# Deeper weight staging, with the hidden-layer rows and the index scratch moved into existing buffers, and the index computation split in two

A Trainium2 kernel in raw Bass, reviewed for correctness before it was run.

## The reference

~~~python
import numpy as np
import jax
import jax.numpy as jnp
def _softmax(x, axis=-1):
    return jax.nn.softmax(x, axis=axis)
def _gelu(x):
    return jax.nn.gelu(x, approximate=True)
def _silu(x):
    return jax.nn.silu(x)
def _sigmoid(x):
    return jax.nn.sigmoid(x)
def _layernorm(x, axis=-1, eps=1e-05):
    m = jnp.mean(x, axis=axis, keepdims=True)
    v = jnp.var(x, axis=axis, keepdims=True)
    return (x - m) / jnp.sqrt(v + eps)
def _scatter_add(tgt, idx, src, axis=0):
    return tgt.at[idx].add(src)
def _segment_sum(src, seg, n):
    return jax.ops.segment_sum(src, seg, n)
kernel_name = 'mk_rec_standalone_d1_rec_r8_72999e'
def setup_inputs(seed: int=0):
    np.random.seed(seed)
    _w = jnp.asarray
    def _rec_inputs():
        import jax
        import jax.numpy as jnp
        _rk = jax.random.key(seed)
        r_ids = jnp.stack([jax.random.randint(jax.random.fold_in(jax.random.fold_in(_rk, 1), 0), (2048,), 449, 999945, jnp.int32), jax.random.randint(jax.random.fold_in(jax.random.fold_in(_rk, 1), 1), (2048,), 18, 999839, jnp.int32), jax.random.randint(jax.random.fold_in(jax.random.fold_in(_rk, 1), 2), (2048,), 611, 999903, jnp.int32), jax.random.randint(jax.random.fold_in(jax.random.fold_in(_rk, 1), 3), (2048,), 200, 999716, jnp.int32), jax.random.randint(jax.random.fold_in(jax.random.fold_in(_rk, 1), 4), (2048,), 1, 999701, jnp.int32), jax.random.randint(jax.random.fold_in(jax.random.fold_in(_rk, 1), 5), (2048,), 64, 999919, jnp.int32), jax.random.randint(jax.random.fold_in(jax.random.fold_in(_rk, 1), 6), (2048,), 28, 999409, jnp.int32), jax.random.randint(jax.random.fold_in(jax.random.fold_in(_rk, 1), 7), (2048,), 49, 999881, jnp.int32), jax.random.randint(jax.random.fold_in(jax.random.fold_in(_rk, 1), 8), (2048,), 81, 999921, jnp.int32), jax.random.randint(jax.random.fold_in(jax.random.fold_in(_rk, 1), 9), (2048,), 341, 999959, jnp.int32), jax.random.randint(jax.random.fold_in(jax.random.fold_in(_rk, 1), 10), (2048,), 145, 999885, jnp.int32), jax.random.randint(jax.random.fold_in(jax.random.fold_in(_rk, 1), 11), (2048,), 1564, 999830, jnp.int32), jax.random.randint(jax.random.fold_in(jax.random.fold_in(_rk, 1), 12), (2048,), 427, 999549, jnp.int32), jax.random.randint(jax.random.fold_in(jax.random.fold_in(_rk, 1), 13), (2048,), 331, 999050, jnp.int32), jax.random.randint(jax.random.fold_in(jax.random.fold_in(_rk, 1), 14), (2048,), 3, 999906, jnp.int32), jax.random.randint(jax.random.fold_in(jax.random.fold_in(_rk, 1), 15), (2048,), 62, 999689, jnp.int32), jax.random.randint(jax.random.fold_in(jax.random.fold_in(_rk, 1), 16), (2048,), 30, 999653, jnp.int32), jax.random.randint(jax.random.fold_in(jax.random.fold_in(_rk, 1), 17), (2048,), 574, 999883, jnp.int32), jax.random.randint(jax.random.fold_in(jax.random.fold_in(_rk, 1), 18), (2048,), 275, 999449, jnp.int32), jax.random.randint(jax.random.fold_in(jax.random.fold_in(_rk, 1), 19), (2048,), 6, 999437, jnp.int32), jax.random.randint(jax.random.fold_in(jax.random.fold_in(_rk, 1), 20), (2048,), 171, 999767, jnp.int32), jax.random.randint(jax.random.fold_in(jax.random.fold_in(_rk, 1), 21), (2048,), 782, 999991, jnp.int32), jax.random.randint(jax.random.fold_in(jax.random.fold_in(_rk, 1), 22), (2048,), 11, 999726, jnp.int32), jax.random.randint(jax.random.fold_in(jax.random.fold_in(_rk, 1), 23), (2048,), 276, 999500, jnp.int32), jax.random.randint(jax.random.fold_in(jax.random.fold_in(_rk, 1), 24), (2048,), 29, 999909, jnp.int32), jax.random.randint(jax.random.fold_in(jax.random.fold_in(_rk, 1), 25), (2048,), 42, 124982, jnp.int32)], axis=1)
        return r_ids
    r_ids = _rec_inputs()
    def _L0_rec_setup():
        import jax, jax.numpy as jnp
        import numpy as np
        B, F, E, H = (512, 26, 64, 125000)
        D = F * E
        key = jax.random.key(seed)
        ks = jax.random.split(key, 12)
        s = 0.02
        return {'ids': jax.random.randint(ks[0], (B, F), 0, H), 'emb': jax.random.normal(ks[1], (H, E), jnp.float32) * s, 'cross_w': jax.random.normal(ks[2], (3, D), jnp.float32) * s, 'cross_b': jnp.zeros((3, D), jnp.float32), 'w1': jax.random.normal(ks[3], (D, 1024), jnp.float32) * s, 'b1': jnp.zeros((1024,), jnp.float32), 'w2': jax.random.normal(ks[4], (1024, 512), jnp.float32) * s, 'b2': jnp.zeros((512,), jnp.float32), 'w3': jax.random.normal(ks[5], (512, 256), jnp.float32) * s, 'b3': jnp.zeros((256,), jnp.float32), 'out_w': jax.random.normal(ks[6], (D + 256, 1), jnp.float32) * s, 'out_b': jnp.zeros((), jnp.float32)}
    _L0_rec_all = _L0_rec_setup()
    _L0_rec_in = {k: v for k, v in _L0_rec_all.items() if k in ('emb', 'cross_w', 'cross_b', 'w1', 'b1', 'w2', 'b2', 'w3', 'b3', 'out_w', 'out_b')}
    del _L0_rec_all
    return {'r_ids': r_ids, 'L0_rec_emb': _L0_rec_in['emb'], 'L0_rec_cross_w': _L0_rec_in['cross_w'], 'L0_rec_cross_b': _L0_rec_in['cross_b'], 'L0_rec_w1': _L0_rec_in['w1'], 'L0_rec_b1': _L0_rec_in['b1'], 'L0_rec_w2': _L0_rec_in['w2'], 'L0_rec_b2': _L0_rec_in['b2'], 'L0_rec_w3': _L0_rec_in['w3'], 'L0_rec_b3': _L0_rec_in['b3'], 'L0_rec_out_w': _L0_rec_in['out_w'], 'L0_rec_out_b': _L0_rec_in['out_b']}
def reference(r_ids, L0_rec_emb, L0_rec_cross_w, L0_rec_cross_b, L0_rec_w1, L0_rec_b1, L0_rec_w2, L0_rec_b2, L0_rec_w3, L0_rec_b3, L0_rec_out_w, L0_rec_out_b):
    import jax
    import jax.numpy as jnp
    def _L0_rec_ref(ids, emb, cross_w, cross_b, w1, b1, w2, b2, w3, b3, out_w, out_b):
        import jax, jax.numpy as jnp
        import numpy as np
        B, F, E, H = (512, 26, 64, 125000)
        D = F * E
        x0 = emb[ids].reshape(ids.shape[0], -1)
        x = x0
        for i in range(cross_w.shape[0]):
            s = x @ cross_w[i]
            x = x0 * s[:, None] + cross_b[i] + x
        h = jax.nn.relu(x0 @ w1 + b1)
        h = jax.nn.relu(h @ w2 + b2)
        h = jax.nn.relu(h @ w3 + b3)
        logit = jnp.concatenate([x, h], axis=1) @ out_w + out_b
        return jax.nn.sigmoid(logit)
    y = _L0_rec_ref(r_ids, L0_rec_emb, L0_rec_cross_w, L0_rec_cross_b, L0_rec_w1, L0_rec_b1, L0_rec_w2, L0_rec_b2, L0_rec_w3, L0_rec_b3, L0_rec_out_w, L0_rec_out_b)
    return y
_drawn_inputs = setup_inputs
def setup_inputs(seed=0):
    import zlib
    import numpy as np
    out = dict(_drawn_inputs(seed))
    spreads = {'L0_rec_cross_b': (0.0, 0.8),
     'L0_rec_b1': (0.0, 0.8),
     'L0_rec_b2': (0.0, 0.8),
     'L0_rec_b3': (0.0, 0.494)}
    factors = {'L0_rec_emb': 8.0,
     'L0_rec_cross_w': 8.0,
     'L0_rec_w1': 8.0,
     'L0_rec_w2': 8.0,
     'L0_rec_w3': 8.0}
    for name, (base, spread) in spreads.items():
        noise = np.random.default_rng([zlib.crc32(name.encode()), seed]).standard_normal(out[name].shape)
        drawn = base * np.exp(spread * noise) if base else spread * noise
        out[name] = jnp.asarray(drawn.astype(out[name].dtype))
    for name, factor in factors.items():
        out[name] = (out[name] * factor).astype(out[name].dtype)
    return out
~~~

## The kernel before

This version passed the check below.

~~~python
import concourse.bass as bass
from concourse import mybir
from contextlib import ExitStack
def dcn_ranker_kernel(nc, r_ids, emb, cross_w, cross_b, w1, b1, w2, b2, w3, b3, out_w, out_b, out):
    F32 = mybir.dt.float32
    F32R = mybir.dt.float32r
    I32 = mybir.dt.int32
    ALU = mybir.AluOpType
    ACT = mybir.ActivationFunctionType
    P = 128
    B, F = r_ids.shape
    H, E = emb.shape
    D = F * E
    N1, N2, N3 = w1.shape[1], w2.shape[1], w3.shape[1]
    CROSS = cross_w.shape[0]
    TILES = B // P
    K1, K2, K3 = D // P, N1 // P, N2 // P
    VECS = CROSS + 1
    W1C = N1 + VECS
    FPK = P // E
    GK = 4
    GROUPS = [list(range(k, min(k + GK, K1))) for k in range(0, K1, GK)]
    NG = len(GROUPS)
    NF = [len(g) * FPK for g in GROUPS]
    F0 = [g[0] * FPK for g in GROUPS]
    cut = -(-W1C // 3)
    cut += cut % 2
    PIECES = [(0, cut), (cut, W1C - (W1C - cut) // 2), (W1C - (W1C - cut) // 2, W1C)]
    assert all((b - a) % 2 == 0 and 256 <= b - a <= 512 for a, b in PIECES)
    HB = N1 // P // 2
    assert N1 % P == 0 and N2 == 4 * P and N3 <= 512 and NG % 2 == 0 and HB * P <= 512
    STAGE = N1
    W2K, W3K = STAGE // N2, STAGE // N3
    LOADS = [("w1", k, 1) for k in range(K1)]
    LOADS += [("w2", k, W2K) for k in range(0, K2, W2K)]
    LOADS += [("w3", k, W3K) for k in range(0, K3, W3K)]
    SLOTS = 2
    W1_SPLIT, W2_SPLIT, W3_SPLIT = K1, K1 + K2 // W2K, len(LOADS)
    ctx = ExitStack()
    with ctx:
        def sb(name, shape, dt=F32):
            return ctx.enter_context(nc.sbuf_tensor(name, shape, dt))
        def pb(name):
            return ctx.enter_context(nc.psum_tensor(name, [P, 512], F32))
        def sem(name):
            return ctx.enter_context(nc.semaphore(name))
        w1_hi, w1_lo = sb("w1_hi", [P, K1, W1C], F32R), sb("w1_lo", [P, K1, W1C], F32R)
        w2_hi, w2_lo = sb("w2_hi", [P, K2, N2], F32R), sb("w2_lo", [P, K2, N2], F32R)
        w3_hi, w3_lo = sb("w3_hi", [P, K3, N3], F32R), sb("w3_lo", [P, K3, N3], F32R)
        stage = sb("stage", [P, SLOTS, STAGE])
        b1_rows, b2_rows, b3_rows = sb("b1_rows", [P, N1]), sb("b2_rows", [P, N2]), sb("b3_rows", [P, N3])
        out_w_rows = sb("out_w_rows", [P, N3])
        out_b_rows = sb("out_b_rows", [P, 1])
        x_raw = sb("x_raw", [P, D])
        xT_hi, xT_lo = sb("xT_hi", [P, K1, P], F32R), sb("xT_lo", [P, K1, P], F32R)
        h1 = sb("h1", [P, N1])
        h1T_hi, h1T_lo = sb("h1T_hi", [P, K2, P], F32R), sb("h1T_lo", [P, K2, P], F32R)
        h2 = sb("h2", [P, N2])
        h2T_hi, h2T_lo = sb("h2T_hi", [P, K3, P], F32R), sb("h2T_lo", [P, K3, P], F32R)
        h3 = sb("h3", [P, N3])
        ids = sb("ids", [P, TILES * F], I32)
        idx = sb("idx", [P, TILES * F], I32)
        tile_idx = sb("tile_idx", [P, F], I32)
        clamped, wrap = h1[:, 0:TILES * F], h1[:, 512:512 + TILES * F]
        VR = (2 * CROSS + 1) * K1
        vec_rows = sb("vec_rows", [VR, P])
        vec_cols = sb("vec_cols", [P, VR])
        identity = sb("identity", [P, P])
        ones = sb("ones", [P, P])
        bias_sums = sb("bias_sums", [P, CROSS, K1])
        products = sb("products", [P, K1])
        partials = sb("partials", [P, CROSS])
        consts = sb("consts", [P, CROSS])
        dots = sb("dots", [P, TILES, VECS])
        h3_dots = sb("h3_dots", [P, TILES])
        scale = sb("scale", [P, TILES])
        term = sb("term", [P, TILES])
        logits = sb("logits", [P, TILES])
        result = sb("result", [P, TILES])
        table = sb("table", [P, 1])
        l1_bank = [pb(f"l1_bank{i}") for i in range(3)]
        l23_bank = pb("l23_bank")
        x_bank = [pb(f"x_bank{i}") for i in range(2)]
        h_bank = [pb(f"h_bank{i}") for i in range(2)]
        ids_loaded = sem("ids_loaded")
        vecs_loaded = sem("vecs_loaded")
        rows_loaded = sem("rows_loaded")
        stage_loaded = [sem(f"stage_loaded{i}") for i in range(SLOTS)]
        hi_split = sem("hi_split")
        weights_split = sem("weights_split")
        identity_set = sem("identity_set")
        ones_set = sem("ones_set")
        vecs_transposed = sem("vecs_transposed")
        vec_cols_ready = sem("vec_cols_ready")
        cross_hi_ready = sem("cross_hi_ready")
        cross_ready = sem("cross_ready")
        partials_ready = sem("partials_ready")
        consts_summed = sem("consts_summed")
        gathered = [sem(f"gathered{g}") for g in range(NG)]
        gather_begun = sem("gather_begun")
        idx_ready = sem("idx_ready")
        x_transposed = sem("x_transposed")
        xT_hi_ready = sem("xT_hi_ready")
        xT_ready = sem("xT_ready")
        l1_done = sem("l1_done")
        h1_ready = sem("h1_ready")
        h1_transposed = sem("h1_transposed")
        h1T_hi_ready = sem("h1T_hi_ready")
        h1T_ready = sem("h1T_ready")
        l2_done = sem("l2_done")
        h2_ready = sem("h2_ready")
        h2_transposed = sem("h2_transposed")
        h2T_hi_ready = sem("h2T_hi_ready")
        h2T_ready = sem("h2T_ready")
        l3_done = sem("l3_done")
        h3_ready = sem("h3_ready")
        h3_read = sem("h3_read")
        chained = sem("chained")
        logits_ready = sem("logits_ready")
        result_ready = sem("result_ready")
        stored = sem("stored")
        block = ctx.enter_context(nc.Block())
        @block.sync
        def _(sync):
            sync.dma_start(ids[:, :], r_ids.rearrange("(p t) f -> p (t f)", p=P)).then_inc(ids_loaded, 16)
            for n, (name, k, m) in enumerate(LOADS):
                if n >= SLOTS:
                    sync.wait_ge(weights_split, n - SLOTS + 1)
                src = {"w1": w1, "w2": w2, "w3": w3}[name][k * P:(k + m) * P, :]
                dst = stage[:, n % SLOTS, :]
                if m > 1:
                    src = src.rearrange("(m p) c -> p m c", m=m)
                    dst = dst.rearrange("p (m c) -> p m c", m=m)
                sync.dma_start(dst, src).then_inc(stage_loaded[n % SLOTS], 16)
            sync.wait_ge(result_ready, 1)
            sync.dma_start(out[:, 0].rearrange("(p t) -> p t", p=P), result[:, :]).then_inc(stored, 16)
            sync.wait_ge(stored, 16)
        @block.gpsimd
        def _(pool):
            pool.memset(identity[:, :], 0.0).then_inc(identity_set, 1)
            pool.wait_ge(identity_set, 1)
            pool.affine_select(out=identity[:, :], in_=identity[:, :], compare_op=ALU.not_equal, fill=1.0,
                               base=0, pattern=[[-1, P]], channel_multiplier=1).then_inc(identity_set, 1)
            pool.memset(ones[:, :], 1.0).then_inc(ones_set, 1)
            with pool.Fori(0, TILES) as t:
                for g in range(NG):
                    pool.wait_ge(idx_ready, NG * t + g + 1)
                    pool.sem_inc(gather_begun, 1)
                    for f in range(F0[g], F0[g] + NF[g]):
                        pool.indirect_dma_start(
                            out=x_raw[:, f * E:(f + 1) * E], out_offset=None, in_=emb,
                            in_offset=bass.IndirectOffsetOnAxis(ap=tile_idx[:, f:f + 1], axis=0),
                        ).then_inc(gathered[g], 16)
        @block.scalar
        def _(act):
            act.dma_start(vec_rows[0:CROSS * K1, :], cross_w.rearrange("v (k p) -> (v k) p", p=P)).then_inc(vecs_loaded, 16)
            act.dma_start(vec_rows[CROSS * K1:VECS * K1, :],
                          out_w[0:D, 0].rearrange("(k p) -> k p", p=P)).then_inc(vecs_loaded, 16)
            act.dma_start(vec_rows[VECS * K1:VR, :], cross_b.rearrange("v (k p) -> (v k) p", p=P)).then_inc(vecs_loaded, 16)
            for rows, src in ((b1_rows, b1), (b2_rows, b2), (b3_rows, b3), (out_b_rows, out_b)):
                act.dma_start(rows[:, :], src.rearrange("(o n) -> o n", o=1).broadcast_to([P, src.shape[0]])).then_inc(rows_loaded, 16)
            act.dma_start(out_w_rows[:, :],
                          out_w[D:D + N3, 0].rearrange("(o n) -> o n", o=1).broadcast_to([P, N3])).then_inc(rows_loaded, 16)
            act.wait_ge(ones_set, 1)
            act.activation(table[:, :], ones[:, 0:1], ACT.Sigmoid)
            def split_hi(n):
                name, k, m = LOADS[n]
                act.wait_ge(stage_loaded[n % SLOTS], 16 * (n // SLOTS + 1))
                dst = {"w1": w1_hi, "w2": w2_hi, "w3": w3_hi}[name][:, k:k + m, 0:STAGE // m]
                src = stage[:, n % SLOTS, :].rearrange("p (m c) -> p m c", m=m)
                act.activation(dst, src, ACT.Copy).then_inc(hi_split, 1)
            def x_hi(t, g):
                act.wait_ge(x_transposed, NG * t + g + 1)
                ks, n = GROUPS[g], len(GROUPS[g])
                act.activation(xT_hi[:, ks[0]:ks[0] + n, :].rearrange("p k b -> p (k b)"),
                               x_bank[g % 2][:, 0:n * P], ACT.Copy).then_inc(xT_hi_ready, 1)
            def h1_hi(t):
                for half in range(2):
                    act.wait_ge(h1_transposed, 2 * t + half + 1)
                    act.activation(h1T_hi[:, half * HB:(half + 1) * HB, :].rearrange("p k b -> p (k b)"),
                                   h_bank[half][:, 0:HB * P], ACT.Relu).then_inc(h1T_hi_ready, 1)
            def h2_hi(t):
                act.wait_ge(h2_transposed, t + 1)
                act.activation(h2T_hi[:, :, :].rearrange("p k b -> p (k b)"), h_bank[0][:, 0:K3 * P],
                               ACT.Relu).then_inc(h2T_hi_ready, 1)
            def step(t, first=False, second=False, last=False):
                for g in range(NG):
                    if first:
                        for k in GROUPS[g]:
                            split_hi(k)
                        if g == 0:
                            x_hi(0, 0)
                    if g < NG - 1:
                        x_hi(t, g + 1)
                    elif first:
                        for n in range(W1_SPLIT, len(LOADS)):
                            split_hi(n)
                        x_hi(t + 1, 0)
                    elif not last:
                        x_hi(t + 1, 0)
                    if g == 0 and not first and not second:
                        h2_hi(t - 2)
                h1_hi(t)
            act.wait_ge(vecs_transposed, 1)
            act.activation(vec_cols[:, :], h_bank[0][:, 0:VR], ACT.Copy).then_inc(vec_cols_ready, 1)
            act.wait_ge(vec_cols_ready, 1)
            act.activation(w1_hi[:, :, N1:W1C], vec_cols[:, 0:VECS * K1].rearrange("p (v k) -> p k v", v=VECS),
                           ACT.Copy).then_inc(cross_hi_ready, 1)
            step(0, first=True)
            step(1, second=True)
            with act.Fori(2, TILES - 1) as t:
                step(t)
            step(TILES - 1, last=True)
            h2_hi(TILES - 2)
            h2_hi(TILES - 1)
            act.wait_ge(logits_ready, 1)
            act.activation(result[:, :], logits[:, :], ACT.Sigmoid).then_inc(result_ready, 1)
        @block.vector
        def _(dve):
            links = [0]
            def link(instruction):
                links[0] += 1
                instruction.then_inc(chained, 1)
                dve.wait_ge(chained, links[0])
            def split_lo(n):
                name, k, m = LOADS[n]
                dve.wait_ge(hi_split, n + 1)
                hi, lo = {"w1": (w1_hi, w1_lo), "w2": (w2_hi, w2_lo), "w3": (w3_hi, w3_lo)}[name]
                src = stage[:, n % SLOTS, :].rearrange("p (m c) -> p m c", m=m)
                dve.tensor_tensor(lo[:, k:k + m, 0:STAGE // m], src, hi[:, k:k + m, 0:STAGE // m].bitcast(F32),
                                  ALU.subtract).then_inc(weights_split, 1)
            def copy_idx(t, g):
                dve.tensor_copy(tile_idx[:, F0[g]:F0[g] + NF[g]], idx[:, bass.ds(t * F + F0[g], NF[g])]).then_inc(idx_ready, 1)
            def x_lo(t, g, next_tile=True):
                dve.wait_ge(xT_hi_ready, NG * t + g + 1)
                ks, n = GROUPS[g], len(GROUPS[g])
                dve.tensor_tensor(xT_lo[:, ks[0]:ks[0] + n, :].rearrange("p k b -> p (k b)"), x_bank[g % 2][:, 0:n * P],
                                  xT_hi[:, ks[0]:ks[0] + n, :].rearrange("p k b -> p (k b)").bitcast(F32),
                                  ALU.subtract).then_inc(xT_ready, 1)
                if next_tile:
                    copy_idx(t + 1, g)
            def relu_lo(bank, cols, hi, lo, done):
                dve.scalar_tensor_tensor(out=lo, in0=bank[:, 0:cols], scalar=0.0, in1=hi.bitcast(F32),
                                         op0=ALU.max, op1=ALU.subtract).then_inc(done, 1)
            def l1_out(t):
                dve.wait_ge(l1_done, t + 1)
                for (a, b), bank in zip(PIECES, l1_bank):
                    e = min(b, N1)
                    last = dve.tensor_tensor(h1[:, a:e], bank[:, 0:e - a], b1_rows[:, a:e], ALU.add)
                a = PIECES[-1][0]
                dve.tensor_copy(dots[:, bass.ds(t, 1), :].rearrange("p t v -> p (t v)"),
                                l1_bank[-1][:, N1 - a:W1C - a]).then_inc(h1_ready, 1)
            def l2_out(t):
                dve.wait_ge(l2_done, t + 1)
                dve.tensor_tensor(h2[:, :], l23_bank[:, 0:N2], b2_rows[:, :], ALU.add).then_inc(h2_ready, 1)
            def l3_out(t):
                dve.wait_ge(l3_done, t + 1)
                dve.tensor_tensor(h3[:, :], l23_bank[:, 0:N3], b3_rows[:, :], ALU.add).then_inc(h3_ready, 1)
                dve.wait_ge(h3_ready, t + 1)
                dve.scalar_tensor_tensor(out=h3[:, :], in0=h3[:, :], scalar=0.0, in1=out_w_rows[:, :], op0=ALU.max,
                                         op1=ALU.mult, accum_out=h3_dots[:, bass.ds(t, 1)]).then_inc(h3_read, 1)
            def h1_lo(t):
                for half in range(2):
                    dve.wait_ge(h1T_hi_ready, 2 * t + half + 1)
                    part = slice(half * HB, (half + 1) * HB)
                    relu_lo(h_bank[half], HB * P, h1T_hi[:, part, :].rearrange("p k b -> p (k b)"),
                            h1T_lo[:, part, :].rearrange("p k b -> p (k b)"), h1T_ready)
            def h2_lo(t):
                dve.wait_ge(h2T_hi_ready, t + 1)
                relu_lo(h_bank[0], K3 * P, h2T_hi[:, :, :].rearrange("p k b -> p (k b)"),
                        h2T_lo[:, :, :].rearrange("p k b -> p (k b)"), h2T_ready)
            def cross_consts():
                b = vec_cols[:, VECS * K1:VR].rearrange("p (v k) -> p v k", v=CROSS)
                link(dve.tensor_copy(bias_sums[:, 0, :], b[:, 0, :]))
                for i in range(1, CROSS):
                    link(dve.tensor_tensor(bias_sums[:, i, :], bias_sums[:, i - 1, :], b[:, i, :], ALU.add))
                for i in range(CROSS):
                    link(dve.tensor_tensor_reduce(out=products[:, :], in0=bias_sums[:, i, :],
                                                  in1=vec_cols[:, (i + 1) * K1:(i + 2) * K1], scale=1.0, scalar=0.0,
                                                  op0=ALU.mult, op1=ALU.add, accum_out=partials[:, i:i + 1]))
                dve.tensor_copy(products[:, 0:1], partials[:, 0:1]).then_inc(partials_ready, 1)
                dve.wait_ge(consts_summed, 1)
                link(dve.tensor_copy(consts[:, :], h_bank[1][:, 0:CROSS]))
            def step(t, first=False, second=False, before_last=False, last=False):
                for g in range(NG):
                    if first:
                        for k in GROUPS[g]:
                            split_lo(k)
                        if g == 0:
                            x_lo(0, 0)
                    if g < NG - 1:
                        x_lo(t, g + 1, next_tile=not last)
                    elif first:
                        for n in range(W1_SPLIT, len(LOADS)):
                            split_lo(n)
                        x_lo(t + 1, 0)
                    elif not last:
                        x_lo(t + 1, 0, next_tile=not before_last)
                    if g == 0 and not first and not second:
                        h2_lo(t - 2)
                    if g == 1 and not first and not second:
                        l3_out(t - 2)
                l1_out(t)
                if not first:
                    l2_out(t - 1)
                h1_lo(t)
            dve.wait_ge(ids_loaded, 16)
            link(dve.tensor_scalar(clamped, ids[:, :], float(-H), float(H - 1), ALU.max, ALU.min))
            link(dve.tensor_scalar(wrap, clamped, 0.0, float(H), ALU.is_lt, ALU.mult))
            link(dve.tensor_tensor(idx[:, :], clamped, wrap, ALU.add))
            for g in range(NG):
                copy_idx(0, g)
            dve.wait_ge(cross_hi_ready, 1)
            dve.tensor_tensor(w1_lo[:, :, N1:W1C], vec_cols[:, 0:VECS * K1].rearrange("p (v k) -> p k v", v=VECS),
                              w1_hi[:, :, N1:W1C].bitcast(F32), ALU.subtract).then_inc(cross_ready, 1)
            cross_consts()
            dve.wait_ge(rows_loaded, 5 * 16)
            step(0, first=True)
            step(1, second=True)
            T = TILES - 1
            with dve.Fori(2, T - 1) as t:
                step(t)
            step(T - 1, before_last=True)
            step(T, last=True)
            h2_lo(T - 1)
            l3_out(T - 1)
            l2_out(T)
            h2_lo(T)
            l3_out(T)
            link(dve.tensor_scalar(scale[:, :], dots[:, :, 0], 1.0, None, ALU.add))
            for i in range(1, CROSS):
                link(dve.tensor_tensor(term[:, :], scale[:, :], dots[:, :, i], ALU.mult))
                link(dve.scalar_tensor_tensor(out=scale[:, :], in0=term[:, :], scalar=consts[:, i - 1:i], in1=scale[:, :],
                                              op0=ALU.add, op1=ALU.add))
            link(dve.tensor_tensor(term[:, :], scale[:, :], dots[:, :, CROSS], ALU.mult))
            dve.wait_ge(h3_read, TILES)
            link(dve.scalar_tensor_tensor(out=term[:, :], in0=term[:, :], scalar=consts[:, CROSS - 1:CROSS],
                                          in1=h3_dots[:, :], op0=ALU.add, op1=ALU.add))
            dve.tensor_scalar(logits[:, :], term[:, :], out_b_rows[:, 0:1], None, ALU.add).then_inc(logits_ready, 1)
        @block.tensor
        def _(pe):
            def three_passes(bank_of, hi, lo, w_hi, w_lo, k, last_k):
                for n, (x, w) in enumerate(((hi, w_hi), (hi, w_lo), (lo, w_hi))):
                    for bank, a, b in bank_of:
                        done = pe.matmul(bank[:, 0:b - a], x[:, k, :], w[:, k, a:b],
                                         start=(k == 0 and n == 0), stop=(k == last_k and n == 2))
                return done
            def transpose_x(t, g):
                if not (isinstance(t, int) and NG * t + g < 2):
                    pe.wait_ge(xT_ready, NG * t + g - 1)
                pe.wait_ge(gathered[g], 16 * NF[g] * (t + 1))
                for i, k in enumerate(GROUPS[g]):
                    done = pe.transpose(x_bank[g % 2][:, i * P:(i + 1) * P], x_raw[:, k * P:(k + 1) * P], identity[:, :])
                done.then_inc(x_transposed, 1)
            def l1(t, g, first=False):
                if g == 0 and not first:
                    pe.wait_ge(h1_ready, t)
                pe.wait_ge(xT_ready, NG * t + g + 1)
                for k in GROUPS[g]:
                    if first:
                        pe.wait_ge(weights_split, k + 1)
                    done = three_passes([(l1_bank[i], a, b) for i, (a, b) in enumerate(PIECES)],
                                        xT_hi, xT_lo, w1_hi, w1_lo, k, K1 - 1)
                if g == NG - 1:
                    done.then_inc(l1_done, 1)
            def transpose_h1(t):
                pe.wait_ge(h1_ready, t + 1)
                for half in range(2):
                    for i in range(HB):
                        k = half * HB + i
                        done = pe.transpose(h_bank[half][:, i * P:(i + 1) * P], h1[:, k * P:(k + 1) * P], identity[:, :])
                    done.then_inc(h1_transposed, 1)
            def l2(t, first=False, reread=True):
                if first:
                    pe.wait_ge(weights_split, W2_SPLIT)
                if reread:
                    pe.wait_ge(h3_ready, t)
                pe.wait_ge(h1T_ready, 2 * t + 2)
                for k in range(K2):
                    done = three_passes([(l23_bank, 0, N2)], h1T_hi, h1T_lo, w2_hi, w2_lo, k, K2 - 1)
                done.then_inc(l2_done, 1)
            def transpose_h2(t):
                pe.wait_ge(h2_ready, t + 1)
                pe.wait_ge(h1T_ready, 2 * t + 3)
                transpose_h2_now()
            def transpose_h2_now():
                for i in range(K3):
                    done = pe.transpose(h_bank[0][:, i * P:(i + 1) * P], h2[:, i * P:(i + 1) * P], identity[:, :])
                done.then_inc(h2_transposed, 1)
            def l3(t):
                pe.wait_ge(h2T_ready, t + 1)
                for k in range(K3):
                    done = three_passes([(l23_bank, 0, N3)], h2T_hi, h2T_lo, w3_hi, w3_lo, k, K3 - 1)
                done.then_inc(l3_done, 1)
            def step(t, first=False, second=False, last=False):
                for g in range(NG):
                    if first:
                        l1(t, g, first)
                    if g < NG - 1:
                        transpose_x(t, g + 1)
                    elif not last:
                        transpose_x(t + 1, 0)
                    if not first:
                        l1(t, g)
                    if g == 0 and not first and not second:
                        transpose_h2(t - 2)
                    if g == 1 and not first and not second:
                        l3(t - 2)
                if not first:
                    l2(t - 1, first=second, reread=not second)
                transpose_h1(t)
            pe.wait_ge(identity_set, 2)
            pe.wait_ge(vecs_loaded, 3 * 16)
            pe.transpose(h_bank[0][:, 0:VR], vec_rows[:, :], identity[0:VR, 0:VR]).then_inc(vecs_transposed, 1)
            pe.wait_ge(ones_set, 1)
            pe.wait_ge(partials_ready, 1)
            pe.matmul(h_bank[1][:, 0:CROSS], ones[:, :], partials[:, :], start=True, stop=True).then_inc(consts_summed, 1)
            pe.wait_ge(cross_ready, 1)
            transpose_x(0, 0)
            step(0, first=True)
            step(1, second=True)
            with pe.Fori(2, TILES - 1) as t:
                step(t)
            T = TILES - 1
            step(T, last=True)
            transpose_h2(T - 1)
            l3(T - 1)
            l2(T)
            pe.wait_ge(h2_ready, T + 1)
            transpose_h2_now()
            l3(T)
_INS = ["r_ids", "L0_rec_emb", "L0_rec_cross_w", "L0_rec_cross_b", "L0_rec_w1", "L0_rec_b1", "L0_rec_w2", "L0_rec_b2",
        "L0_rec_w3", "L0_rec_b3", "L0_rec_out_w", "L0_rec_out_b"]
def kernel(**inputs):
    import numpy as _np
    import concourse.bacc as _bacc
    from concourse import mybir as _mybir
    from concourse.bass_utils import run_bass_kernel_spmd as _run
    nc = _bacc.Bacc("TRN2", target_bir_lowering=False, num_devices=1)
    arrays, args = {}, []
    for name in _INS:
        a = _np.ascontiguousarray(inputs[name])
        if a.ndim == 0:
            a = a.reshape(1)
        arrays[f"in_{name}"] = a
        args.append(nc.dram_tensor(f"in_{name}", a.shape, _mybir.dt.from_np(a.dtype), kind="ExternalInput").ap())
    rows = inputs["r_ids"].shape[0]
    args.append(nc.dram_tensor("out_0", (rows, 1), _mybir.dt.float32, kind="ExternalOutput").ap())
    dcn_ranker_kernel(nc, *args)
    r = _run(nc, [arrays], core_ids=[0])
    return r.results[0]["out_0"]
~~~

## The change

The weight load pipeline gets four staging slots instead of two, so that more weight DMAs are in flight while ScalarE and VectorE split the rows into high and low parts. To pay for the SBUF, `h1`, `h2` and `h3` become views of stage slots 2 and 3, which are free once all weights are split. The float scratch for the index computation moves into the tail of `x_raw`. The indices of tile 0 are computed first, so its first gather group can start before the remaining indices are ready.

~~~diff
--- before.py
+++ after.py
@@ -33,9 +33,9 @@
     W2K, W3K = STAGE // N2, STAGE // N3
     LOADS = [("w1", k, 1) for k in range(K1)]
     LOADS += [("w2", k, W2K) for k in range(0, K2, W2K)]
     LOADS += [("w3", k, W3K) for k in range(0, K3, W3K)]
-    SLOTS = 2
+    SLOTS = 4
     W1_SPLIT, W2_SPLIT, W3_SPLIT = K1, K1 + K2 // W2K, len(LOADS)
     ctx = ExitStack()
     with ctx:
         def sb(name, shape, dt=F32):
@@ -47,22 +47,21 @@
         w1_hi, w1_lo = sb("w1_hi", [P, K1, W1C], F32R), sb("w1_lo", [P, K1, W1C], F32R)
         w2_hi, w2_lo = sb("w2_hi", [P, K2, N2], F32R), sb("w2_lo", [P, K2, N2], F32R)
         w3_hi, w3_lo = sb("w3_hi", [P, K3, N3], F32R), sb("w3_lo", [P, K3, N3], F32R)
         stage = sb("stage", [P, SLOTS, STAGE])
+        h1, h2, h3 = stage[:, 2, :], stage[:, 3, 0:N2], stage[:, 3, N2:N2 + N3]
         b1_rows, b2_rows, b3_rows = sb("b1_rows", [P, N1]), sb("b2_rows", [P, N2]), sb("b3_rows", [P, N3])
         out_w_rows = sb("out_w_rows", [P, N3])
         out_b_rows = sb("out_b_rows", [P, 1])
         x_raw = sb("x_raw", [P, D])
         xT_hi, xT_lo = sb("xT_hi", [P, K1, P], F32R), sb("xT_lo", [P, K1, P], F32R)
-        h1 = sb("h1", [P, N1])
         h1T_hi, h1T_lo = sb("h1T_hi", [P, K2, P], F32R), sb("h1T_lo", [P, K2, P], F32R)
-        h2 = sb("h2", [P, N2])
         h2T_hi, h2T_lo = sb("h2T_hi", [P, K3, P], F32R), sb("h2T_lo", [P, K3, P], F32R)
-        h3 = sb("h3", [P, N3])
         ids = sb("ids", [P, TILES * F], I32)
         idx = sb("idx", [P, TILES * F], I32)
         tile_idx = sb("tile_idx", [P, F], I32)
-        clamped, wrap = h1[:, 0:TILES * F], h1[:, 512:512 + TILES * F]
+        assert D - 2 * TILES * F >= NF[0] * E
+        clamped, wrap = x_raw[:, D - TILES * F:D], x_raw[:, D - 2 * TILES * F:D - TILES * F]
         VR = (2 * CROSS + 1) * K1
         vec_rows = sb("vec_rows", [VR, P])
         vec_cols = sb("vec_cols", [P, VR])
         identity = sb("identity", [P, P])
@@ -241,9 +240,11 @@
                     copy_idx(t + 1, g)
             def relu_lo(bank, cols, hi, lo, done):
                 dve.scalar_tensor_tensor(out=lo, in0=bank[:, 0:cols], scalar=0.0, in1=hi.bitcast(F32),
                                          op0=ALU.max, op1=ALU.subtract).then_inc(done, 1)
-            def l1_out(t):
+            def l1_out(t, first=False):
+                if first:
+                    dve.wait_ge(weights_split, len(LOADS))
                 dve.wait_ge(l1_done, t + 1)
                 for (a, b), bank in zip(PIECES, l1_bank):
                     e = min(b, N1)
                     last = dve.tensor_tensor(h1[:, a:e], bank[:, 0:e - a], b1_rows[:, a:e], ALU.add)
@@ -299,17 +300,22 @@
                     if g == 0 and not first and not second:
                         h2_lo(t - 2)
                     if g == 1 and not first and not second:
                         l3_out(t - 2)
-                l1_out(t)
+                l1_out(t, first)
                 if not first:
                     l2_out(t - 1)
                 h1_lo(t)
+            def to_indices(a, b):
+                c, w = clamped[:, a:b], wrap[:, a:b]
+                link(dve.tensor_scalar(c, ids[:, a:b], float(-H), float(H - 1), ALU.max, ALU.min))
+                link(dve.tensor_scalar(w, c, 0.0, float(H), ALU.is_lt, ALU.mult))
+                link(dve.tensor_tensor(idx[:, a:b], c, w, ALU.add))
             dve.wait_ge(ids_loaded, 16)
-            link(dve.tensor_scalar(clamped, ids[:, :], float(-H), float(H - 1), ALU.max, ALU.min))
-            link(dve.tensor_scalar(wrap, clamped, 0.0, float(H), ALU.is_lt, ALU.mult))
-            link(dve.tensor_tensor(idx[:, :], clamped, wrap, ALU.add))
-            for g in range(NG):
+            to_indices(0, F)
+            copy_idx(0, 0)
+            to_indices(F, TILES * F)
+            for g in range(1, NG):
                 copy_idx(0, g)
             dve.wait_ge(cross_hi_ready, 1)
             dve.tensor_tensor(w1_lo[:, :, N1:W1C], vec_cols[:, 0:VECS * K1].rearrange("p (v k) -> p k v", v=VECS),
                               w1_hi[:, :, N1:W1C].bitcast(F32), ALU.subtract).then_inc(cross_ready, 1)
~~~

## The check

The check is the build for the chip, then a run in the instruction-level simulator with its race detector on. The run must end, and the outputs must be finite and agree with the reference within bounds. The ways it can end:

A. it passes
B. a data race: two accesses to the same memory (SBUF, PSUM or DRAM) that nothing orders, a PSUM bank conflict among them
C. a semaphore race: a wait that different increments can meet, or an increment or clear that is not ordered with a wait and can change what the wait sees
D. deadlock or hang: instructions wait on each other for ever, whether the build finds the cycle, the simulator stops, or the run times out
E. NaN or inf turns up in an output or on the way
F. wrong values: finite, but they differ from the reference by more than the check allows
G. a read of memory that was never written or still holds another tile's data, or an access out of bounds
H. the build refuses the kernel: no space, an operand or instruction that the hardware rules do not allow, or a check of the builder such as low-precision accumulation
I. the chip stops the program with an error

## The review, before the run

Numbers: K1=13, NG=4, NF=[8,8,8,2], TILES=16, F=26, D=1664, and `LOADS` has 13+4+1=18 entries.

**Stage slots as h1/h2/h3 (least trusted).**
- Slot 2 receives loads 2, 6, 10 and 14. Slot 3 receives 3, 7, 11 and 15. Loads 16 and 17 go to slots 0 and 1.
- The first overwrite is `l1_out(0)`, which now runs `dve.wait_ge(weights_split, len(LOADS))`, that is 18.
- Each increment comes from a `split_lo(n)` that waited on `hi_split` n+1. That increment comes from a `split_hi(n)` that waited on `stage_loaded`. The wait therefore covers the DMA write, the ScalarE read and the VectorE read of every load.
- All 18 `split_lo` calls precede `l1_out(0)` in VectorE's own program, so the wait cannot block for ever.
- `h2` is first written in `l2_out(0)` during step 1, and `h3` later still. Both come after that wait on the same engine.
- `h2` takes columns 0:512 of slot 3 and `h3` takes 512:768, so they are disjoint.
- Later reuse against PE's transposes keeps the old `h1_ready`, `l1_done`, `h2_ready` and `l2_done` chain.

**Staging ring.**
- Load n waits for `weights_split` ≥ n−3, so load n−4 has been split.
- There is one semaphore per slot, and `16 * (n // SLOTS + 1)` follows `SLOTS`.
- Two loads of one slot are never in flight together, so an early partial increment cannot satisfy a wait.

**Scratch in x_raw.**
- `clamped` is columns 1248:1664 and `wrap` is 832:1248.
- Gather groups write 0:512, 512:1024, 1024:1536 and 1536:1664.
- Only group 0 may run during `to_indices(F, TILES * F)`, and it ends at 512. The assert holds, since 832 ≥ 512.
- Groups 1 to 3 need `idx_ready` ≥ 2. Those copies are issued after the last `link`, which waits for the final index add to complete. Scratch reads and writes therefore finish before any overlapping gather is issued.
- PE reads `x_raw` only after `gathered[g]`, so scratch never reaches a transpose.

**Index order.**
- `to_indices(0, F)` is fully linked before `copy_idx(0, 0)` reads `idx[:, 0:8]`.
- The second call writes `idx[:, 26:416]`, with no overlap.
- `idx_ready` still counts 1 to 4 in group order for tile 0, and `copy_idx(t + 1, g)` is untouched.
- `link` keeps its count in Python and is never called inside a `Fori`. Six links instead of three shift all waits consistently.

**Space.**
- The stage grows by 8192 bytes per partition. The removed `h1`, `h2` and `h3` free 7168, for a net +1024.
- The sum is w1 106912, w2 32768, w3 8192, stage 16384, bias and output rows about 8200, `x_raw` 6656, xT 13312, h1T 8192, h2T 4096, ids/idx/tile_idx about 3430 and small tensors about 2750.
- That is near 210,900 bytes, or about 211,040 with 32-byte padding.
- The Trainium skill's SBUF page gives about 208 KiB usable, which is 212,992. About 1.9 KB remains, which is narrow but enough.

**Shapes and dtypes.**
- `stage[:, 2, :]` is already used as a two-dimensional view in the loads. The kernel already slices views again, as in `b[:, i, :]`.
- Everything stays F32, so the transposes see the same operand types.
- Clamping, wrapping and conversion are the same arithmetic. Indices stay below 2^24 and are exact in fp32.

**Safe and unchanged.** PSUM banks, matmul start flags, fp32r splitting, cross constants and the final logits are untouched. No scratch column is read before it is written. The larger ring only relaxes the sync engine's waits, so it adds no cycle.

Chances: A 93%, B 2%, C 1%, D 1%, E 0.3%, F 0.7%, G 0.5%, H 1.3%, I 0.2%.

Forecast: A

## The result

The version passed the check.

## An earlier try

An earlier version of this change failed with a data race:

~~~text
RaceCondition: Single-core race (core 0)
WRITE(stage) without proper synchronization with prior op READ(stage) which is DVE instruction #45, but this WRITE is only synchronized with DVE instructions through #44.
Prior Instruction I-417 : DVE TensorTensor wait:S[hi_split]>=15 out=[dt.float32r@w2_lo_set+1024:[[4096, 128], [1, 1024]]] in=[dt.float32@stage_set+2048:[[4096, 128], [1, 1024]], dt.float32@w2_hi_set+1024:[[4096, 128], [1, 1024]]] op=AluOpType.subtract  update:S[weights_split]++1
Current Instruction I-428 : DVE TensorTensor wait:S[l1_done]>=1 out=[dt.float32@stage_set+2048:[[4096, 128], [1, 344]]] in=[dt.float32@l1_bank0_set:[[512, 128], [1, 344]], dt.float32@b1_rows_set:[[1024, 128], [1, 344]]] op=AluOpType.add 
~~~

From that version to this one:

~~~diff
--- before.py
+++ after.py
@@ -241,7 +241,9 @@
             def relu_lo(bank, cols, hi, lo, done):
                 dve.scalar_tensor_tensor(out=lo, in0=bank[:, 0:cols], scalar=0.0, in1=hi.bitcast(F32),
                                          op0=ALU.max, op1=ALU.subtract).then_inc(done, 1)
-            def l1_out(t):
+            def l1_out(t, first=False):
+                if first:
+                    dve.wait_ge(weights_split, len(LOADS))
                 dve.wait_ge(l1_done, t + 1)
                 for (a, b), bank in zip(PIECES, l1_bank):
                     e = min(b, N1)
@@ -299,7 +301,7 @@
                         h2_lo(t - 2)
                     if g == 1 and not first and not second:
                         l3_out(t - 2)
-                l1_out(t)
+                l1_out(t, first)
                 if not first:
                     l2_out(t - 1)
                 h1_lo(t)
~~~

## Which parts matter

Each of these was run through the same check:

- the change without its part at lines 37 to 37 (from `SLOTS = 2`) of the kernel before: was refused by the build ("IndexError: index 2 for dimension 1 is out of range [0, 2) for [128, 2, 1024]. Note bass does not support negative indexing. /   line 455, in kernel: dcn_ranker_kernel(nc, *args) /   line 51, in dcn_ranker_kernel: h1, h2, h3 = stage[:, 2, :], stage[:, 3, 0:N2], stage[:, 3, N2:N2 + N3]")

## Why

**The h1 view on stage slot 2.** This is where the earlier try failed. Slot 2 holds loads 2, 6, 10 and 14. The tool message names the last reader: `wait:S[hi_split]>=15` with output `w2_lo_set+1024` is `split_lo(14)`, the load `("w2", 2, 2)`. The writer is the first addition in `l1_out(0)`, into `stage_set+2048`, the start of slot 2. Both run on VectorE.

Program order on one engine did not count as ordering. The skill's VectorE page likewise says that the drain between VectorE instructions does not make a same-engine read-after-write safe. The reported hazard is a write after a read, and the detector wants a semaphore there too.

The old waits fell one split short, which can be counted:
- `l1_done` ≥ 1 needs PE's `weights_split` waits, and those reach only 13, covering loads 0 to 12.
- Load 17 waits for `weights_split` ≥ 17 − 4 + 1 = 14, covering loads 0 to 13. Its data passes through `split_hi(17)` and `hi_split` back to VectorE's wait for 18.
- Nothing covered load 14. This fits "only synchronized with DVE instructions through #44" when the unordered read is #45.

The passing version adds `dve.wait_ge(weights_split, len(LOADS))` in `l1_out(0)`. The value 18 needs every split finished, each behind its ScalarE copy and its DMA. The 18 `split_lo` calls stand earlier in VectorE's program, so the wait can be met. This wait and the argument that carries it are the only difference between the two versions. By the count, waiting for 15 would also cover slot 2 (not run).

**The h2 and h3 views on slot 3.** The last load there is 15. `l2_out(0)` waits for `l2_done`, and PE's first `l2` waits for `W2_SPLIT` = 17, covering loads 0 to 16. So `h2` had an ordering path even without the new wait, and `h3` is written later still. The columns 0:512 and 512:768 do not overlap.

**The size of the ring.** With `SLOTS` left at 2 the build refused `stage[:, 2, :]`, because index 2 is outside `[0, 2)`. The views therefore depend on the larger ring. With four slots and separate `h1`, `h2`, `h3`, the tensors would total about 218,000 bytes per partition, above the 212,992 the review worked with (not run).

**Scratch in x_raw.** Group 0 gathers into columns 0:512, while `wrap` and `clamped` occupy 832:1664. Only group 0 is released before `to_indices(F, TILES * F)`. The other three wait for `idx_ready` ≥ 2, 3 and 4, whose `copy_idx` calls follow the last `link` of that call. Issuing all four copies before the second `to_indices` would let group 1, columns 512:1024, land on `wrap` (not run).

**The index values.** `to_indices(0, F)` ends in a `link`, so `idx[:, 0:26]` is complete before `copy_idx(0, 0)` reads its first eight columns. The second call writes other columns.

**What is not settled.** Neither the scratch move nor the split index computation was tested alone. No run shows whether four slots shorten the kernel.

## On a chip

The pass shows ordering and values in the simulator; nothing shown gives a chip run, so the speed of the four-slot ring and the fp32r results on silicon stay open. Whether the earlier version would have gone wrong on a chip is also open: the code puts further VectorE instructions between the read of load 14 and the write of `h1`, and no run tried it.

## The review in hindsight

The review was right. The deciding step was to name the first overwrite, "The first overwrite is `l1_out(0)`, which now runs `dve.wait_ge(weights_split, len(LOADS))`", and to follow that wait through all three users of a slot, "the DMA write, the ScalarE read and the VectorE read of every load". The VectorE read is the one that the earlier try left unordered.

The scratch check with column ranges and `idx_ready` values was equally concrete. The space sum recomputes to about 210,850 bytes and agrees with the build accepting the kernel.

One thing could have been sharper. The review did not say how far `l1_done` alone reached, so a reader could not tell that the new wait was necessary for `h1` while `h2` already had a path through `W2_SPLIT`. This does not affect the forecast.

## What to carry to other kernels

When a buffer becomes a view of a staging ring, find the last load that uses that slot and count whether the new writer's semaphores reach every reader of it, readers on the writer's own engine included. Earlier position on the same engine did not satisfy the race detector here; a wait on the reader's completion semaphore did. A dependency chain through other engines may stop one step short, so put the numbers in.
